# A change to a kernel

A Trainium2 kernel in raw Bass. Each change is traced through the code before it is run; then its result is given, and at the end why.

## The inputs

From the reference program:

~~~python
kernel_name = 'mk_prb_d2_jaxref_r8_e65a12'
~~~

The reference program's inputs, by name, type and shape:

~~~text
L0_attn_hidden_states: float32 [4, 256, 256]
L0_attn_q_a_w: float32 [192, 256]
L0_attn_q_a_ln_w: float32 [192]
L0_attn_q_a_ln_b: float32 [192]
L0_attn_q_b_w: float32 [2048, 192]
L0_attn_q_rope_w: float32 [1024, 192]
L0_attn_kv_a_w: float32 [128, 256]
L0_attn_kv_a_ln_w: float32 [64]
L0_attn_kv_a_ln_b: float32 [64]
L0_attn_kv_b_w: float32 [4096, 64]
L0_attn_o_w: float32 [256, 2048]
L0_ffn_w_norm: float32 [256]
L0_ffn_w_router: float32 [256, 32]
L0_ffn_w_gate: float32 [32, 256, 176]
L0_ffn_w_up: float32 [32, 256, 176]
L0_ffn_w_down: float32 [32, 176, 256]
L0_ffn_sw_gate: float32 [256, 704]
L0_ffn_sw_up: float32 [256, 704]
L0_ffn_sw_down: float32 [704, 256]
L0_ffn_w_shared_gate: float32 [256, 1]
L1_attn_Wq: float32 [256, 256]
L1_attn_Wk: float32 [256, 256]
L1_attn_Wv: float32 [256, 256]
L1_attn_Wo: float32 [256, 256]
L1_attn_o_norm_w: float32 [16]
L1_ffn_Wg: float32 [8, 256]
L1_ffn_W1: float32 [896, 256]
L1_ffn_W2: float32 [256, 896]
L1_ffn_W3: float32 [896, 256]
L1_ffn_A1: float32 [8, 32, 256]
L1_ffn_B1: float32 [8, 896, 32]
L1_ffn_A2: float32 [8, 32, 896]
L1_ffn_B2: float32 [8, 256, 32]
L1_ffn_A3: float32 [8, 32, 256]
L1_ffn_B3: float32 [8, 896, 32]
~~~

## The kernel

This version passes the check below. Parts that the changes do not touch are left out, as marked.

~~~python
from contextlib import ExitStack
import numpy as np
import concourse.bass as bass
from concourse import mybir
F32 = mybir.dt.float32
BF16 = mybir.dt.bfloat16
U32 = mybir.dt.uint32
ALU = mybir.AluOpType
ACT = mybir.ActivationFunctionType
AX = mybir.AxisListType
P = 128
B, S, D = 4, 256, 256
TOK = B * S
NT = TOK // P
QT = S // P
KD = D // P
H0, QL, KVL, DN, DR, DV = 16, 192, 64, 128, 64, 128
PAIRS = H0 // 2
UNITS = 2 * B
LATW = QL + KVL + 2 * DR
E0, TOPK0, F0, FS, CAP = 32, 4, 176, 704, 128
FH = F0 // 2
NF = -(-FS // P)
SETS = 2
EPP = 5
LOOPED = PAIRS - 2
TURNS = {(0, 0): 0, (1, 2): 1, (3, 1): 2, (4, 2): 3, (6, 1): 4}
GATES = {(0, 2): 0, (2, 1): 1, (4, 0): 2, (5, 2): 3, (7, 1): 4}
HIDDEN = {(0, 2): 0, (2, 1): 1, (4, 1): 2, (5, 2): 3, (7, 1): 4}
FIRST_ROWS, FIRST_GATE, FIRST_HIDDEN = (6, 1), (7, 1), (7, 1)
# ... lines 31 to 33 left out
NB = S // CHUNK
GROUPS = 8
HG = H1 // 2
F1, E1, R1 = 896, 8, 32
ER = E1 * R1
NF1 = F1 // P
CH = 512
BIG = 1e30
HUGE = 3e38
def columns(spec):
    at, out = 0, {}
    for name, n in spec:
        out[name] = (at, n)
        at += n
    return out, at
CF, CF_N = columns([("ident", P), ("q_even", S), ("q_odd", S), ("q_sin", S), ("k_cos", QT * DR), ("k_sin", QT * DR),
# ... lines 50 to 52 left out
CB, CB_N = columns([("ident", P), ("before", P), ("ones", P), ("causal", P)])
BC, BC_N = columns([("lat_w", QL + KVL), ("lat_b", QL + KVL), ("w_norm", D), ("o_norm", D1)])
SMALL = 2304
REGIONS = (SMALL, 4 * NT * D, 17920, 8448, 9728)
SB_COLS = CF_N + BC_N + NT * D + sum(REGIONS)
def tables():
    cf = np.zeros((P, CF_N), np.float32)
    cb = np.zeros((P, CB_N), np.float32)
    def put(name, a):
        at, n = CF[name]
        cf[:, at:at + n] = np.asarray(a, np.float32).reshape(P, n)
    def putb(name, a):
        at, n = CB[name]
        cb[:, at:at + n] = a
# ... lines 67 to 80 left out
    put("iota", np.tile(np.arange(E0), (P, 1)))
    inv1 = (1.0 / np.float32(10000.0) ** (np.arange(0, D1, 2).astype(np.float32) / np.float32(D1))).astype(np.float32)
# ... lines 83 to 88 left out
    def rows(a):
        return np.repeat(a.reshape(QT, P, 1, NB), H1, 2).transpose(1, 0, 2, 3)
# ... lines 91 to 93 left out
    put("later", np.tile(NB - 1 - np.arange(NB), (P, 1)))
# ... lines 95 to 97 left out
    put("slot_expert", np.tile(np.arange(ER) // R1, (P, 1)))
# ... lines 99 to 105 left out
def lay_out(a):
    f = {k: np.asarray(v) for k, v in a.items()}
    def tiles(w):
        return w.reshape(-1, P, w.shape[1]).transpose(1, 0, 2)
    def rep(*v):
        return np.tile(np.concatenate(v)[None, :], (P, 1))
    def swap(w):
        return np.concatenate([w[..., DR // 2:, :], w[..., :DR // 2, :]], -2)
# ... lines 114 to 146 left out
class Strip:
    def __init__(self, whole, at, n):
        self.whole, self.at, self.end = whole, at, at + n
    def take(self, *shape):
        n = int(np.prod(shape))
        assert self.at + n <= self.end, "the strip is full"
        ap = self.whole[:, self.at:self.at + n]
        self.at += n
        if len(shape) == 2:
            return ap.rearrange("p (a b) -> p a b", b=shape[1])
        if len(shape) == 3:
            return ap.rearrange("p (a b c) -> p a b c", b=shape[1], c=shape[2])
        return ap
    def take_b(self, *shape):
        n = int(np.prod(shape))
        ap = self.take(n // 2).bitcast(BF16)
        if len(shape) == 2:
            return ap.rearrange("p (a b) -> p a b", b=shape[1])
        if len(shape) == 3:
            return ap.rearrange("p (a b c) -> p a b c", b=shape[1], c=shape[2])
        return ap
def along(ap, *dims):
    for at, n in dims:
        ap = ap.unsqueeze(at)
        shape = list(ap.shape)
        shape[at] = n
        ap = ap.broadcast_to(shape)
    return ap
def at_least(eng, sem, n):
    if not isinstance(n, int) or n > 0:
        eng.wait_ge(sem, n)
def program(nc, t, y):
    ctx = ExitStack()
    with ctx:
        def sem(name):
            return ctx.enter_context(nc.semaphore(name))
        sb = ctx.enter_context(nc.sbuf_tensor("sb", [P, SB_COLS], F32))
        cb = ctx.enter_context(nc.sbuf_tensor("cb", [P, CB_N], BF16))
        bank = [ctx.enter_context(nc.psum_tensor(f"bank{i}", [P, 512], F32)) for i in range(8)]
        whole = Strip(sb, 0, SB_COLS)
        cf = whole.take(CF_N)
        rows = whole.take(BC_N)
        acc = whole.take(NT, D)
        small = whole.take(SMALL)
        region1 = whole.take(4 * NT * D)
        region2 = whole.take(17920)
        region3 = whole.take(8448)
        region4 = whole.take(9728)
        def strip(region):
            return Strip(region, 0, region.shape[1])
        def table(name, *shape):
            at, n = CF[name]
            ap = cf[:, at:at + n]
            if len(shape) == 2:
                return ap.rearrange("p (a b) -> p a b", b=shape[1])
            return ap
        def row(name):
            at, n = BC[name]
            return rows[:, at:at + n]
        def tableb(name):
            at, n = CB[name]
            return cb[:, at:at + n]
        ident, identb = table("ident"), tableb("ident")
        sm = Strip(small, 0, SMALL)
        stats = sm.take(NT, 6)
        mv = sm.take(NT, 2)
# ... lines 213 to 226 left out
        picked = strip(region1).take(NT * TOPK0, D)
        r2 = strip(region2)
        lat = r2.take(NT, LATW)
        w_lat = r2.take(KD, LATW)
# ... lines 231 to 235 left out
        zeros = small[:, SMALL - D:SMALL]
        r2 = strip(region2)
        qb = [r2.take(2, TOK) for _ in range(2)]
        q_tmp = r2.take(CH)
# ... lines 240 to 242 left out
        w_vo = r2.take(PAIRS, D)
        r3 = strip(region3)
        xe = r3.take(SETS, D)
        w_gu = [r3.take(KD, 2 * F0) for _ in range(SETS)]
        w_dn = [r3.take(2, D) for _ in range(SETS)]
        xeT = [r3.take(KD, P) for _ in range(2)]
        e_act, e_gu, e_hid = r3.take(2, 2, P), r3.take(2, 2, P), r3.take(2, 2, P)
        ye = r3.take(SETS, D)
        r4 = strip(region4)
        w_pair = [r4.take(2 * QL + 2 * 3 * KVL + 2 * D) for _ in range(2)]
# ... lines 253 to 269 left out
        logit1, expo1, prob1 = sm.take(NT, E1), sm.take(NT, E1), sm.take(NT, E1)
        max1, sum1, inv1 = sm.take(NT), sm.take(NT), sm.take(NT)
        top1, top1_at, chosen1 = sm.take(NT, 8), sm.take(NT, 8).bitcast(U32), sm.take(NT, 2)
        share = sm.take(NT, 2)
        bias_g = sm.take(2, QT, HG * NB)
        o_var, o_sd, o_inv = sm.take(NT, H1), sm.take(NT, H1), sm.take(NT, H1)
        assert sm.at <= SMALL - D
        r1 = strip(region1)
        x1T = r1.take(KD, TOK)
        qkT = r1.take(4, TOK)
        v_tok = r1.take(NT, D)
        r1 = Strip(region1, KD * TOK, 4 * TOK + NT * D)
        w2, a2, b2 = r1.take(NF1, D), r1.take(NF1, ER), r1.take(2, D)
        oT = r1.take(KD, TOK)
        xn1 = strip(region2).take(NT, D)
        r2 = strip(region2)
        am_first = [r2.take(2, TOK) for _ in range(2)]
        am_step = [r2.take(2, TOK) for _ in range(2)]
        phase = r2.at
        r2.take(NT * D)
        qk_tok = r2.take(NT, 2 * D)
        rope_tmp = r2.take(2, 2, 2 * D)
        kmean = r2.take(KD, B, H1 * NB)
        kblock = r2.take(KD, B * NB)
        r2 = Strip(region2, phase, NT * D)
        expert_of = [r2.take_b(NT, ER) for _ in range(2)]
        first_maskT = Strip(region2, phase + 7936, TOK).take_b(2, TOK)
        r2 = Strip(region2, phase, region2.shape[1] - phase)
        q_head = [r2.take(HG, S) for _ in range(2)]
        masked = r2.take(4, 3 * P)
        probs1 = r2.take(4, 3 * P)
        probs1T = r2.take(2, 3 * P)
        r2 = Strip(region2, phase, region2.shape[1] - phase)
        h_first = r2.take(NF1, CH)
        h_both = r2.take(NF1, CH)
        f_act, f_hid = r2.take(2, CH), r2.take(2, CH)
        squares = h_both.rearrange("p f n -> p (f n)")[:, 0:NT * D].rearrange("p (t h d) -> p (t h) d", h=H1, d=D1)
        r3 = strip(region3)
        w_qkvg = r3.take(KD, 3 * D + E1)
        w_o1, a13, w13 = r3.take(KD, D), r3.take(KD, 2 * ER), r3.take(KD, 2 * F1)
        rank = r3.take(NT, H1 * NB)
        share_rep = r3.take(4, P)
        r3 = strip(region3)
        am2, am2_tmp = r3.take(2, CH), r3.take(CH)
        r4 = strip(region4)
        b13 = r4.take(2, 2 * F1)
        second_maskT, step_maskT = r4.take_b(2, TOK), r4.take_b(2, TOK)
        shareT = r4.take(2, TOK)
        o_tok = r4.take(NT, D)
        r4 = strip(region4)
        score_blk = r4.take(NT * H1, NB)
        beats_first = [r4.take_b(QT * H1, NB - d) for d in range(1, NB)]
        beats_rest = [r4.take_b((NT - QT) * H1, NB - d) for d in range(1, NB)]
        assert r4.at <= 2 * 2 * F1
        buf = nc.dram_tensor("expert_in", [E0 * CAP, D], F32).ap()
        res = nc.dram_tensor("expert_out", [E0 * CAP, D], F32).ap()
        x_in = [sem(f"x_in{i}") for i in range(4)]
        cf_in, cb_in, rows_in, lat_in, route_in = (sem(n) for n in ("cf_in", "cb_in", "rows_in", "lat_in", "route_in"))
        up_in, down_in, zero_set, zero_in = (sem(n) for n in ("up_in", "down_in", "zero_set", "zero_in"))
        ln_stats, ln_mv, ln_var, ln_sd, ln_rstd = (sem(n) for n in ("ln_stats", "ln_mv", "ln_var", "ln_sd", "ln_rstd"))
        xn_done, ms_step, ms_var, ms_sd, ms_inv, x2_done = (
            sem(n) for n in ("xn_done", "ms_step", "ms_var", "ms_sd", "ms_inv", "x2_done"))
        acc_done = sem("acc_done")
        turned, turned_out = sem("turned"), sem("turned_out")
        lat_mm, lat_out, logit_mm = sem("lat_mm"), sem("lat_out"), sem("logit_mm")
        lat_st, lat_ag, lat_vr, lat_sdev, lat_rs, lat_norm, lat_scaled, lat_rope, lat_done = (
# ... lines 336 to 358 left out
        qkv_mm, rope_mul, rope_add, v_out, qkT_mm, qkT_out = (
            sem(n) for n in ("qkv_mm", "rope_mul", "rope_add", "v_out", "qkT_mm", "qkT_out"))
        kmean_set, kmean_done, blk_mm, blk_step = (sem(n) for n in ("kmean_set", "kmean_done", "blk_mm", "blk_step"))
        blk_beats, blk_count, rest_beats, rest_count = (
            sem(n) for n in ("blk_beats", "blk_count", "rest_beats", "rest_count"))
        r1_step, r1_sub, r1_exp, r1_own, r1_share = (sem(n) for n in ("r1_step", "r1_sub", "r1_exp", "r1_own", "r1_share"))
        fill_mm, fill_out, step_mask, low_rank = (sem(n) for n in ("fill_mm", "fill_out", "step_mask", "low_rank"))
        bl_q, bl_bias, bl_s, bl_min, bl_exp, bl_inv, bl_t, bl_tout, bl_v, bl_o = (
            sem(n) for n in ("bl_q", "bl_bias", "bl_s", "bl_min", "bl_exp", "bl_inv", "bl_t", "bl_tout", "bl_v", "bl_o"))
# ... lines 368 to 371 left out
        def fills():
            out = [("low", j, h, c) for j in range(2) for h in range(2) for c in range(TOK // CH)]
            out += [("mask", k, h, c) for k in range(2) for h in range(2) for c in range(TOK // CH)]
            return out + [("share", k, 0, c) for k in range(2) for c in range(TOK // CH)]
        def turn_bank(g):
            return g % 4 if g < 8 else (2 if g < 12 else 6) + g % 2
        def uses():
            out = [(0, 0)]
            for f in range(1, NF1):
                out += [(f, 0), (f - 1, 1)]
            return out + [(NF1 - 1, 1)]
        first_heads, rest_heads = slice(0, QT * H1), slice(QT * H1, NT * H1)
        def compare(eng, heads, beats, step):
            for d in range(1, NB):
                eng.tensor_tensor(beats[d - 1], score_blk[:, heads, 0:NB - d], score_blk[:, heads, d:NB], ALU.is_ge)\
                    .then_inc(step, 1)
        def count(eng, heads, beats, step, n):
            ranks = rank.rearrange("p t (h n) -> p (t h) n", n=NB)[:, heads, :]
            for d in range(1, NB):
                eng.tensor_tensor(ranks[:, :, d:NB], ranks[:, :, d:NB], beats[d - 1], ALU.add).then_inc(step, 1)
                eng.wait_ge(step, n + 2 * d - 1)
                eng.tensor_tensor(ranks[:, :, 0:NB - d], ranks[:, :, 0:NB - d], beats[d - 1], ALU.subtract)\
                    .then_inc(step, 1)
                eng.wait_ge(step, n + 2 * d)
        block = ctx.enter_context(nc.Block())
        @block.sync
        def _(sp):
# ... lines 399 to 408 left out
            def expert_gate_up(e, s):
                sp.dma_start(w_gu[s], t["w_gate_up"][bass.ds(e, 1)].rearrange("o p k n -> p (o k) n"))\
                    .then_inc(ew_in[s], 16)
            def expert_down(e, s):
                sp.dma_start(w_dn[s][0:FH], t["w_down"][bass.ds(e, 1)].rearrange("o p k n -> p (o k) n"))\
                    .then_inc(ed_in[s], 16)
            def expert_rows(e, s):
                sp.dma_start(xe[:, s, :], buf[bass.ds(e * CAP, CAP), :]).then_inc(eb_in[s], 16)
# ... lines 417 to 419 left out
            sp.wait_ge(zero_set, 1)
            sp.dma_start(buf.rearrange("(r p) d -> p r d", p=P), along(zeros, (1, E0))).then_inc(zero_in, 16)
            def pair_weights(p, i):
                half = [w_eff[i][:, k, :].rearrange("p (g c) -> p g c", g=2)[:, :, DR:3 * DR] for k in range(2)]
                rope = t["w_rope"][bass.ds(p, 1)].rearrange("o l g c -> l (o g) c")
                sp.dma_start(w_pair[i], t["w_pair"][bass.ds(p, 1)].rearrange("o p n -> p (o n)")).then_inc(pair_in[i], 16)
                sp.dma_start(half[0], rope[0:P]).then_inc(pair_in[i], 16)
                sp.dma_start(half[1][0:QL - P], rope[P:QL]).then_inc(pair_in[i], 16)
# ... lines 428 to 434 left out
            def next_experts(base, odd):
                for j in range(EPP):
                    e, s = base + j, (odd + j) % SETS
                    sp.wait_ge(ex_g, e + 1)
                    expert_rows(e + SETS, s)
                    expert_gate_up(e + SETS, s)
                    sp.wait_ge(ex_done, e + 1)
                    expert_down(e + SETS, s)
# ... lines 443 to 469 left out
        def _(pool):
# ... lines 471 to 499 left out
            pool.wait_ge(op_mm, NT)
            pool.memset(kmean, 0.0).then_inc(kmean_set, 1)
            for i in range(NT):
                pool.wait_ge(rope_mul, 3 * i + 3)
# ... lines 504 to 516 left out
        def _(act):
# ... lines 518 to 521 left out
            def turned_copy(g, dst):
                act.wait_ge(turned, g + 1)
                act.activation(dst[:, :, (g % 4) * 2 * P:(g % 4 + 1) * 2 * P],
                               bank[turn_bank(g)][:, :].rearrange("p (k n) -> p k n", k=KD), ACT.Copy)\
                    .then_inc(turned_out, 1)
# ... lines 527 to 544 left out
            def expert_tanh(e, s):
                act.wait_ge(ex_g, e + 1)
                act.activation(e_act[0:FH, s], bank[1][0:FH, 0:2 * P].rearrange("p (f n) -> p f n", f=2), ACT.Tanh,
                               scale=0.5).then_inc(ex_act, 1)
            def experts_in(u, base, odd, count=EPP):
                for place in range(3):
                    j = GATES.get((u, place), count)
                    if j < count:
                        expert_tanh(base + j + 1, (odd + j + 1) % 2)
            def unit(p, u):
                g = UNITS * p + u
                copy_probsT(act, g - 3, (u - 3) % 4)
                act.wait_ge(at_min, g + 1)
                at_least(act, at_t, g - 3)
                for q in range(QT):
                    act.activation(probs[:, u % 4, q, :], bank[3 + u % 2][:, q * S:(q + 1) * S], ACT.Exp, scale=-1.0,
                                   bias=row_min[:, u % 4, q:q + 1], accum_out=row_sum[:, u % 4, q:q + 1])\
                        .then_inc(at_exp, 1)
            def copy_probsT(act, g, slot):
                if isinstance(g, int) and g < 0:
                    return
                act.wait_ge(at_t, g + 1)
                at_least(act, at_pv, g - 1)
                act.activation(probsT[:, slot % 2], bank[5 + slot % 2][:, :].rearrange("p (a b) -> p a b", a=QT), ACT.Copy)\
                    .then_inc(at_tout, 1)
# ... lines 570 to 583 left out
            for i in range(NT):
                act.wait_ge(ln_mv, NT + i + 1)
                act.activation(sd[:, i:i + 1], mv[:, i, 1:2], ACT.Sqrt, bias=table("eps_norm")).then_inc(l1_sd, 1)
                if i in (3, 5, 7):
                    turned_copy(8 + (i - 3) // 2, x1T)
# ... lines 589 to 601 left out
            for n, (what, j, h, c) in enumerate(fills()):
                act.wait_ge(fill_mm, n + 1)
                cols = slice(c * CH, (c + 1) * CH)
                dst = {"low": am_step[j][:, h, cols], "mask": (first_maskT, second_maskT)[j][:, h, cols],
                       "share": shareT[:, j, cols]}[what]
                act.activation(dst, bank[4 + n % 4][:, :], ACT.Copy).then_inc(fill_out, 1)
            def unit1(g, u):
                copy_probs1T(g - 2, (u - 2) % HG)
                act.wait_ge(bl_min, 2 * g + 2)
                at_least(act, bl_t, g - 3)
                at_least(act, bl_inv, g - 3)
                for q, (a, b) in enumerate(((0, P), (P, 3 * P))):
                    act.activation(probs1[:, u % 4, a:b], masked[:, u % 4, a:b], ACT.Exp, scale=-1.0,
                                   bias=row_min[:, u % 4, q:q + 1], accum_out=row_sum[:, u % 4, q:q + 1])\
                        .then_inc(bl_exp, 1)
            def copy_probs1T(g, u):
                if isinstance(g, int) and g < 0:
                    return
                act.wait_ge(bl_t, g + 1)
                at_least(act, bl_v, g - 1)
                act.activation(probs1T[:, u % 2, :], bank[5 + u % 2][:, 0:3 * P], ACT.Copy).then_inc(bl_tout, 1)
# ... lines 623 to 647 left out
        def _(dve):
# ... lines 649 to 654 left out
            dve.wait_ge(ln_mv, NT)
            dve.tensor_scalar(var, mv[:, :, 1], 1e-5, None, ALU.add).then_inc(ln_var, 1)
            dve.wait_ge(ln_sd, 1)
            dve.reciprocal(rstd, sd).then_inc(ln_rstd, 1)
            dve.wait_ge(ln_rstd, 1)
            dve.tensor_tensor(ms, mv[:, :, 1], rstd, ALU.mult).then_inc(ms_step, 1)
            for i in range(NT):
# ... lines 662 to 666 left out
                if i == 1:
                    dve.wait_ge(ms_step, 2)
                    dve.tensor_scalar(ms, ms, 1e-6, None, ALU.add).then_inc(ms_var, 1)
            dve.wait_ge(ms_sd, 1)
            dve.reciprocal(rrms, sd2).then_inc(ms_inv, 1)
# ... lines 672 to 684 left out
            dve.wait_ge(lat_ag, 2 * NT)
            dve.tensor_scalar(lat_var, lat_mv[:, :, 1], 1e-5, None, ALU.add).then_inc(lat_vr, 1)
            scores = [bank[6 + i][:, :].rearrange("p (t n) -> p t n", t=4) for i in range(2)]
            for i in range(2):
                dve.wait_ge(logit_mm, 4 * i + 4)
                dve.tensor_reduce(route_max[:, 4 * i:4 * i + 4], scores[i][:, :, 0:E0], AX.X, ALU.max).then_inc(rt_max, 1)
            for i in range(2):
                dve.wait_ge(rt_max, i + 1)
                dve.tensor_tensor(logit[:, 4 * i:4 * i + 4, :], scores[i][:, :, 0:E0],
                                  along(route_max[:, 4 * i:4 * i + 4], (2, E0)), ALU.subtract).then_inc(rt_sub, 1)
                dve.tensor_copy(gate_z[:, 4 * i:4 * i + 4], scores[i][:, :, E0]).then_inc(rt_sub, 1)
            dve.wait_ge(lat_sdev, 1)
# ... lines 697 to 720 left out
            dve.tensor_reduce(route_sum, expo, AX.X, ALU.add).then_inc(rt_step, 1)
            dve.tensor_scalar(gate1, gate_e, 1.0, None, ALU.add).then_inc(rt_step, 1)
            dve.wait_ge(rt_step, 2)
            dve.reciprocal(route_inv, route_sum).then_inc(rt_step, 1)
            dve.reciprocal(gate, gate1).then_inc(rt_step, 1)
            dve.wait_ge(rt_step, 4)
            dve.tensor_tensor(prob, expo, along(route_inv, (2, E0)), ALU.mult).then_inc(rt_step, 1)
            dve.wait_ge(rt_step, 5)
            for i in range(NT):
# ... lines 730 to 751 left out
            pos = bank[6][:, 0:NT * E0].rearrange("p (t e) -> p t e", e=E0)
            dve.tensor_tensor(onehot, onehot, along(pos, (2, TOPK0)), ALU.mult).then_inc(rt_step, 1)
            n = 9 + 2 * NT
            dve.wait_ge(rt_step, n)
            dve.tensor_reduce(place4, flat, AX.X, ALU.add).then_inc(rt_step, 1)
            dve.wait_ge(rt_step, n + 1)
            dve.tensor_scalar(over, place4, CAP - 0.5, None, ALU.is_gt).then_inc(rt_step, 1)
            dve.tensor_scalar(clipped, place4, CAP - 1.0, None, ALU.min).then_inc(rt_step, 1)
            dve.wait_ge(rt_step, n + 3)
            dve.scalar_tensor_tensor(source_f, chosen_flat, float(CAP), clipped, ALU.mult, ALU.add).then_inc(rt_step, 1)
# ... lines 762 to 777 left out
            def rows_out(s):
                dve.tensor_copy(xeT[s], bank[1][:, 0:KD * P].rearrange("p (k n) -> p k n", k=KD)).then_inc(ex_tout, 1)
            def results_out(e, s, rows):
                dve.wait_ge(ex_done, e + 1)
                dve.wait_ge(ye_free, e + 1)
                dve.tensor_copy(ye[:, s, :], bank[1][:, KD * P:KD * P + D]).then_inc(ex_y, 1)
                if rows:
                    rows_out(1 - s)
            def hidden(e, s):
                dve.wait_ge(ex_act, e + 1)
                gate_up = bank[1][0:FH, :].rearrange("p (j f n) -> p j f n", j=2, f=2)
                dve.scalar_tensor_tensor(e_gu[0:FH, s], e_act[0:FH, s], 1.0, gate_up[:, 0], ALU.add, ALU.mult)\
                    .then_inc(ex_gu, 1)
                dve.wait_ge(ex_gu, e + 1)
                dve.scalar_tensor_tensor(e_hid[0:FH, s], e_gu[0:FH, s], 0.5, gate_up[:, 1], ALU.mult, ALU.mult)\
                    .then_inc(ex_h, 1)
            def experts_in(u, place, base, odd, count=EPP):
                j = TURNS.get((u, place), EPP)
                if j <= count and j < EPP:
                    results_out(base + j, (odd + j) % 2, j < count)
                j = HIDDEN.get((u, place), count)
                if j < count:
                    hidden(base + j + 1, (odd + j + 1) % 2)
            def effective_qk(p, i):
                dve.wait_ge(at_m, 2 * p + 1)
                at_least(dve, at_q, 6 * (p - 1))
                m = bank[0][:, :].rearrange("p (h k n) -> p h k n", h=2, k=2)
                for h, a in ((0, 0), (1, 3 * DR)):
                    dve.tensor_copy(w_eff[i][:, 0, a:a + DR], m[:, h, 0, 0:KVL])
                    ins = dve.tensor_copy(w_eff[i][0:QL - P, 1, a:a + DR], m[0:QL - P, h, 1, 0:KVL])
                ins.then_inc(at_eff, 1)
            def effective_vo(p, where):
                dve.wait_ge(at_m, 2 * p + 2)
                for h in range(2):
                    rows_h = slice(h * KVL, (h + 1) * KVL)
                    ins = dve.tensor_copy(w_vo[rows_h, bass.ds(p, 1), :], where[rows_h, h * D:(h + 1) * D].unsqueeze(1))
                ins.then_inc(at_eff, 1)
            def queries(p, m, i, where):
# ... lines 816 to 821 left out
                dve.tensor_tensor(dst.rearrange("p (b s) -> p b s", s=S),
                                  where[:, :].rearrange("p (b s) -> p b s", s=S),
                                  along(table(name), (1, CH // S)), ALU.mult).then_inc(at_qrope, 1)
                if j == 2:
                    dve.wait_ge(at_qrope, 6 * p + m + 1)
# ... lines 827 to 830 left out
            def minimum(g, u):
                dve.wait_ge(at_s, g + 1)
                at_least(dve, at_exp, 2 * g - 6)
                dve.tensor_reduce(row_min[:, u % 4, :], bank[3 + u % 2][:, :].rearrange("p (q n) -> p q n", q=QT),
                                  AX.X, ALU.min).then_inc(at_min, 1)
            def normalise(g, u):
                dve.wait_ge(at_exp, 2 * g + 2)
                dve.reciprocal(row_inv[:, u % 4, :], row_sum[:, u % 4, :]).then_inc(at_inv, 1)
                dve.wait_ge(at_inv, g + 1)
                for q in range(QT):
                    ins = dve.tensor_scalar(probs[:, u % 4, q, :], probs[:, u % 4, q, :], row_inv[:, u % 4, q:q + 1], None,
                                            ALU.mult)
                ins.then_inc(at_norm, 1)
            def context(g, p, u):
                dve.wait_ge(at_pv, g + 1)
                b, h = u // 2, u % 2
                dve.tensor_copy(ctxT[h * KVL:(h + 1) * KVL, bass.ds(p, 1), b * S:(b + 1) * S],
                                bank[2 + 5 * h][0:KVL, 0:S].unsqueeze(1)).then_inc(at_ctx, 1)
# ... lines 849 to 866 left out
            def first_expert(u, place):
                if (u, place) == FIRST_ROWS:
                    dve.wait_ge(ex_t, 1)
                    rows_out(0)
                if (u, place) == FIRST_HIDDEN:
                    hidden(0, 0)
# ... lines 873 to 882 left out
            G = PAIRS * UNITS
# ... lines 884 to 887 left out
            def normal1(i):
                dve.wait_ge(l1_sd, i + 1)
                dve.reciprocal(rstd[:, i:i + 1], sd[:, i:i + 1]).then_inc(ln_rstd, 1)
                dve.wait_ge(ln_rstd, i + 2)
                dve.tensor_scalar(xn1[:, i, :], acc[:, i, :], mv[:, i, 0:1], rstd[:, i:i + 1], ALU.subtract, ALU.mult)\
                    .then_inc(xn_done, 1)
# ... lines 894 to 911 left out
            for i in range(NT):
                dve.wait_ge(qkv_mm, i + 1)
                at_least(dve, rope_add, i - 1)
                src = bank[4 + 2 * (i % 2)][:, :].rearrange("p (h d) -> p h d", d=D1)
                cos_t = table("cos1", QT, D1)[:, i % QT, :]
                sin_t = table("sin1", QT, D1)[:, i % QT, :]
                by_cos = rope_tmp[:, i % 2, 0, :].rearrange("p (h d) -> p h d", d=D1)
                by_sin = rope_tmp[:, i % 2, 1, :].rearrange("p (h d) -> p h d", d=D1)
                half = D1 // 2
                dve.tensor_tensor(by_cos, src, along(cos_t, (1, 2 * H1)), ALU.mult).then_inc(rope_mul, 1)
                dve.tensor_tensor(by_sin[:, :, 0:half], src[:, :, half:D1], along(sin_t[:, 0:half], (1, 2 * H1)), ALU.mult)\
                    .then_inc(rope_mul, 1)
                dve.tensor_tensor(by_sin[:, :, half:D1], src[:, :, 0:half], along(sin_t[:, half:D1], (1, 2 * H1)), ALU.mult)\
                    .then_inc(rope_mul, 1)
            dve.wait_ge(v_out, NT)
            dve.tensor_reduce(max1, logit1, AX.X, ALU.max).then_inc(r1_step, 1)
            dve.wait_ge(r1_step, 1)
            dve.tensor_tensor(logit1, logit1, along(max1, (2, E1)), ALU.subtract).then_inc(r1_sub, 1)
            dve.wait_ge(qkT_out, NT)
            dve.tensor_reduce(kblock, qkT[:, 2:4, :].rearrange("p k (n c) -> p k n c", c=CHUNK), AX.X, ALU.add)\
                .then_inc(kmean_done, 1)
            dve.wait_ge(kmean_done, 1)
            dve.wait_ge(kmean_set, 1)
            for k in range(KD):
                for h in range(HG):
                    at = (k * HG + h) * NB
                    dve.tensor_scalar(kmean[:, k, :, at:at + NB], kblock[:, k, :].rearrange("p (b n) -> p b n", n=NB),
                                      table("head_mean")[:, h:h + 1], None, ALU.mult).then_inc(kmean_done, 1)
            dve.wait_ge(r1_exp, 1)
            dve.tensor_reduce(sum1, expo1, AX.X, ALU.add).then_inc(r1_step, 1)
            dve.wait_ge(r1_step, 2)
            dve.reciprocal(inv1, sum1).then_inc(r1_step, 1)
            dve.wait_ge(r1_step, 3)
            dve.tensor_tensor(prob1, expo1, along(inv1, (2, E1)), ALU.mult).then_inc(r1_step, 1)
            dve.wait_ge(r1_step, 4)
            for i in range(NT):
                dve.max(top1[:, i, :], prob1[:, i, :]).then_inc(r1_step, 1)
            for i in range(NT):
                dve.wait_ge(r1_step, 5 + i)
                dve.max_index(top1_at[:, i, :], top1[:, i, :], prob1[:, i, :]).then_inc(r1_step, 1)
            dve.wait_ge(r1_step, 4 + 2 * NT)
            dve.tensor_copy(chosen1, top1_at[:, :, 0:2]).then_inc(r1_step, 1)
            dve.tensor_tensor(sum1, top1[:, :, 0], top1[:, :, 1], ALU.add).then_inc(r1_step, 1)
            dve.wait_ge(r1_step, 6 + 2 * NT)
            dve.reciprocal(inv1, sum1).then_inc(r1_step, 1)
            g_b = score_blk.rearrange("p (b n) m -> p b (n m)", b=B)
            for i in range(2):
                dve.wait_ge(blk_mm, 4 * i + 4)
                dve.tensor_tensor(g_b[:, 2 * i:2 * i + 2, :], bank[i][:, :].rearrange("p (b n) -> p b n", b=2),
                                  along(table("keep"), (1, 2)), ALU.mult).then_inc(blk_step, 1)
            dve.tensor_copy(rank.rearrange("p t (h n) -> p (t h) n", n=NB), along(table("later"), (1, NT * H1))).then_inc(blk_step, 1)
            dve.wait_ge(blk_step, 2)
            dve.tensor_tensor(g_b, g_b, along(table("force"), (1, B)), ALU.add).then_inc(blk_step, 1)
            dve.wait_ge(blk_step, 4)
            compare(dve, rest_heads, beats_rest, rest_beats)
            compare(dve, first_heads, beats_first, blk_beats)
            for k in range(2):
                for i in range(NT):
                    dve.tensor_scalar(expert_of[k][:, i, :], table("slot_expert"), chosen1[:, i, k:k + 1], None,
                                      ALU.is_equal).then_inc(r1_own, 1)
            dve.wait_ge(r1_step, 7 + 2 * NT)
            dve.tensor_tensor(share, top1[:, :, 0:2], along(inv1, (2, 2)), ALU.mult).then_inc(r1_step, 1)
            dve.wait_ge(r1_step, 8 + 2 * NT)
            for n in range(2 * NT):
                k, i = n // NT, n % NT
                if n >= 4:
                    dve.wait_ge(fill_mm, 16 + n // 4)
                dve.tensor_scalar(share_rep[:, n % 4, :], table("ones"), share[:, i, k:k + 1], None, ALU.mult)\
                    .then_inc(r1_share, 1)
            dve.wait_ge(blk_beats, NB - 1)
            count(dve, first_heads, beats_first, blk_count, 0)
            def own_queries(G, b, k, u):
                at_least(dve, bl_s, HG * (G - 1))
                dve.tensor_scalar(q_head[k][:, u, :], qkT[:, k, bass.ds(b * S, S)], table("head_scale")[:, u:u + 1], None,
                                  ALU.mult).then_inc(bl_q, 1)
            def own_bias(G, b, k):
                at_least(dve, bl_min, 2 * HG * (G - 1))
                if not (isinstance(b, int) and b == 0):
                    dve.wait_ge(rest_count, 2 * (NB - 1))
                half = slice(k * HG * NB, (k + 1) * HG * NB)
                dve.tensor_scalar(bias_g[:, k], rank[:, bass.ds(QT * b, QT), half], TOPK1 - 0.5, BIG, ALU.is_gt, ALU.mult)\
                    .then_inc(bl_bias, 1)
                dve.wait_ge(bl_bias, 2 * G + 1)
                dve.tensor_tensor(bias_g[:, k], bias_g[:, k],
                                  table("future").rearrange("p (q n) -> p q n", q=QT)[:, :, half], ALU.max)\
                    .then_inc(bl_bias, 1)
            def masked_minimum(g, G, k, u, meanwhile):
                dve.wait_ge(bl_s, g + 1)
                dve.wait_ge(bl_bias, 2 * G + 2)
                at_least(dve, bl_exp, 2 * g - 6)
                meanwhile()
                for q, (a, b) in enumerate(((0, P), (P, 3 * P))):
                    n = (b - a) // CHUNK
                    dve.tensor_tensor_reduce(
                        masked[:, u % 4, a:b].rearrange("p (n c) -> p n c", c=CHUNK),
                        bank[3 + u % 2][:, a:b].rearrange("p (n c) -> p n c", c=CHUNK),
                        along(bias_g[:, k, q, u * NB:u * NB + n], (2, CHUNK)), 1.0, HUGE, ALU.add, ALU.min,
                        row_min[:, u % 4, q:q + 1]).then_inc(bl_min, 1)
            def inverse(g, u):
                dve.wait_ge(bl_exp, 2 * g + 2)
                at_least(dve, bl_o, g - 3)
                dve.reciprocal(row_inv[:, u % 4, :], row_sum[:, u % 4, :]).then_inc(bl_inv, 1)
            def head_out(g, b, k, u):
                dve.wait_ge(bl_v, g + 1)
                dve.wait_ge(bl_inv, g + 1)
                h = (k * HG + u) * D1
                dve.tensor_tensor(o_tok[:, bass.ds(QT * b, QT), h:h + D1],
                                  bank[2 + 5 * (u % 2)][:, 0:2 * P].rearrange("p (q n) -> p q n", q=QT)[:, :, u * D1:(u + 1) * D1],
                                  along(row_inv[:, u % 4, :], (2, D1)), ALU.mult).then_inc(bl_o, 1)
            def group(G, b, k, before, after):
                if after is not None:
                    own_bias(G + 1, after, 1 - k)
                for u in range(HG):
                    g = HG * G + u
                    masked_minimum(g, G, k, u, lambda: own_queries(G + 1, after, 1 - k, u) if after is not None else None)
                    if u >= 4:
                        head_out(g - 4, b, k, u - 4)
                    elif before is not None:
                        head_out(g - 4, before, 1 - k, u + 4)
                    if u >= 2 or before is not None:
                        inverse(g - 2, (u - 2) % HG)
            own_bias(0, 0, 0)
            for u in range(HG):
                own_queries(0, 0, 0, u)
            group(0, 0, 0, None, 0)
            with dve.Fori(0, GROUPS // 2 - 1) as i:
                group(2 * i + 1, i, 1, i, i + 1)
                group(2 * i + 2, i + 1, 0, i, i + 1)
            group(GROUPS - 1, B - 1, 1, B - 1, None)
            G = GROUPS * HG
            inverse(G - 2, HG - 2)
# ... lines 1043 to 1053 left out
            dve.wait_ge(on_step, 3)
            dve.tensor_tensor(o_heads, o_heads, along(o_inv_f, (2, D1)), ALU.mult).then_inc(on_step, 1)
            dve.wait_ge(on_step, 4)
            dve.tensor_tensor(o_heads, o_heads, along(row("o_norm"), (1, NT * H1)), ALU.mult).then_inc(on_done, 2)
            m = 0
            for c in range(TOK // CH):
# ... lines 1060 to 1090 left out
        def _(pe):
            def turn(g, src, ready):
                pe.wait_ge(ready, 2 * (g % 4) + 2)
                at_least(pe, turned_out, g - 3)
                for k in range(KD):
                    for i in range(2):
                        mm = pe.transpose(bank[g % 4][:, (2 * k + i) * P:(2 * k + i + 1) * P],
                                          src[:, 2 * (g % 4) + i, k * P:(k + 1) * P], ident)
                mm.then_inc(turned, 1)
# ... lines 1100 to 1119 left out
            def shared_up(u):
                f, c = u // 2, u % 2
                at_least(pe, sh_act, 2 * u - 2)
                for j in range(2):
                    for k in range(KD):
                        mm = pe.matmul(bank[2 * (u % 2) + j][:, :],
                                       sw_up[:, k, (j * NF + f) * P:(j * NF + f + 1) * P],
                                       x2T[:, k, c * CH:(c + 1) * CH], start=(k == 0), stop=(k == KD - 1))
                mm.then_inc(sh_mm, 1)
            def latents_turn(i):
                at_least(pe, latT_out, 2 * i - 2)
                dst = bank[4 + i % 2][:, :].rearrange("p (a n) -> p a n", a=4)
                pe.transpose(dst[:, 0, :], lat[:, i, 0:P], ident)
                pe.transpose(dst[:, 1, :], kv_tok[:, i, 0:2 * KVL], ident)
                pe.transpose(dst[:, 2, :], kv_tok[:, i, KVL:3 * KVL], ident)
                pe.transpose(dst[0:QL - P, 3, :], lat[:, i, P:QL], ident).then_inc(latT_mm, 1)
            pe.wait_ge(up_in, 16)
            for u in range(2 * NF):
# ... lines 1138 to 1161 left out
            def rows_turn(s, before):
                pe.wait_ge(eb_in[s], 16 * before + 16)
                for k in range(KD):
                    mm = pe.transpose(bank[1][:, k * P:(k + 1) * P], xe[:, s, k * P:(k + 1) * P], ident)
                return mm
            def gate_up(e, s, before):
                pe.wait_ge(ex_tout, e + 1)
                pe.wait_ge(ew_in[s], 16 * before + 16)
                for j in range(4):
                    for k in range(KD):
                        mm = pe.matmul(bank[1][0:FH, j * P:(j + 1) * P], w_gu[s][:, k, j * FH:(j + 1) * FH],
                                       xeT[s][:, k, :], start=(k == 0), stop=(k == KD - 1))
                mm.then_inc(ex_g, 1)
            def down(e, s, before):
                pe.wait_ge(ed_in[s], 16 * before + 16)
                for f in range(2):
                    mm = pe.matmul(bank[1][:, KD * P:KD * P + D], e_hid[0:FH, s, f, :], w_dn[s][0:FH, f, :],
                                   start=(f == 0), stop=(f == 1))
                mm.then_inc(ex_done, 1)
            def experts_in(u, place, base, before, odd, count=EPP):
                j = TURNS.get((u, place), EPP)
                if j <= count and j < EPP:
                    pe.wait_ge(ex_h, base + j + 1)
                    if j < count:
                        rows_turn((odd + j + 1) % 2, before + (odd + j + 1) // 2)
                    down(base + j, (odd + j) % 2, before + (odd + j) // 2)
                j = GATES.get((u, place), count)
                if j < count:
                    gate_up(base + j + 1, (odd + j + 1) % 2, before + (odd + j + 1) // 2)
            def first_expert(u, place):
                if (u, place) == FIRST_ROWS:
                    rows_turn(0, 0).then_inc(ex_t, 1)
                if (u, place) == FIRST_GATE:
                    gate_up(0, 0, 0)
            def merge_qk(p, i, turn_):
                pe.wait_ge(pair_in[i], 48 * turn_ + 48)
                at_least(pe, at_qrope, 6 * p)
                for h in range(2):
                    for k, n in ((0, P), (1, QL - P)):
                        mm = pe.matmul(bank[0][0:n, (2 * h + k) * P:(2 * h + k + 1) * P], w_q[i][:, h, k * P:k * P + n],
                                       w_vk[i][:, h, KVL:3 * KVL], start=True, stop=True)
                mm.then_inc(at_m, 1)
            def merge_vo(p, i, where):
                for h in range(2):
                    mm = pe.matmul(where[:, h * D:(h + 1) * D], w_vk[i][:, h, h * KVL:h * KVL + 2 * KVL], w_o[i][:, h, :],
                                   start=True, stop=True)
                mm.then_inc(at_m, 1)
            def project(p, m, i, where):
                c, part = m // 3, (2, 0, 1)[m % 3]
                for k in range(2):
                    mm = pe.matmul(where[:, :], w_eff[i][:, k, part * P:(part + 1) * P],
                                   qk[:, 3 * k, c * CH:(c + 1) * CH], start=(k == 0), stop=(k == 1))
                mm.then_inc(at_q, 1)
            def scores(g, p, u, i):
                b, h = u // 2, u % 2
                pe.wait_ge(at_qe, 4 * p + 2 * (b // 2) + 2)
                at_least(pe, at_exp, 2 * g - 2)
                for q in range(QT):
                    mm = pe.matmul(bank[3 + u % 2][:, q * S:(q + 1) * S],
                                   qb[i][:, h, b * S + q * P:b * S + (q + 1) * P], qk[:, 1 + h, b * S:(b + 1) * S],
                                   start=True, stop=True)
                mm.then_inc(at_s, 1)
            def probs_turn(g, u):
                pe.wait_ge(at_norm, g + 1)
                at_least(pe, at_tout, g - 1)
                dst = bank[5 + u % 2][:, :].rearrange("p (k n) -> p k n", k=QT)
                for k in range(QT):
                    for q in range(QT):
                        mm = pe.transpose(dst[:, k, q * P:(q + 1) * P], probs[:, u % 4, q, k * P:(k + 1) * P], ident)
                mm.then_inc(at_t, 1)
            def values(g, u):
                b, h = u // 2, u % 2
                pe.wait_ge(at_tout, g + 1)
                at_least(pe, at_ctx, g - 1)
                for k in range(QT):
                    mm = pe.matmul(bank[2 + 5 * h][0:KVL, 0:S], kv_tok[:, QT * b + k, 0:KVL],
                                   probsT[:, u % 2, k, :], start=(k == 0), stop=(k == QT - 1))
                mm.then_inc(at_pv, 1)
# ... lines 1240 to 1276 left out
            G = PAIRS * UNITS
# ... lines 1278 to 1282 left out
            def turn1(g, src, ready, n):
                pe.wait_ge(ready, n)
                at_least(pe, turned_out, g - 1)
                for k in range(KD):
                    for i in range(2):
                        mm = pe.transpose(bank[turn_bank(g)][:, (2 * k + i) * P:(2 * k + i + 1) * P],
                                          src[:, 2 * (g % 4) + i, k * P:(k + 1) * P], ident)
                mm.then_inc(turned, 1)
            for i in range(NT):
# ... lines 1292 to 1297 left out
                if i in (3, 5, 7):
                    g = 8 + (i - 3) // 2
                    turn1(g, xn1, xn_done, NT + 2 * (g % 4) + 2)
            pe.wait_ge(op_add, NT)
            pe.wait_ge(w3_in, 64)
            for i in range(NT):
                if i == 4:
                    turn1(11, xn1, xn_done, 2 * NT)
                pe.wait_ge(turned_out, 9 + i // 2)
                at_least(pe, rope_mul, 3 * (i - 1))
                at_least(pe, v_out, i - 1)
                for part, (a, b) in enumerate(((0, 2 * D), (2 * D, 3 * D + E1))):
                    for k in range(KD):
                        mm = pe.matmul(bank[4 + 2 * (i % 2) + part][:, 0:b - a], x1T[:, k, i * P:(i + 1) * P],
                                       w_qkvg[:, k, a:b], start=(k == 0), stop=(k == KD - 1))
                mm.then_inc(qkv_mm, 1)
            for i in range(NT):
                pe.wait_ge(rope_add, i + 1)
                at_least(pe, qkT_out, i - 3)
                for j in range(4):
                    mm = pe.transpose(bank[i % 4][:, j * P:(j + 1) * P], qk_tok[:, i, j * P:(j + 1) * P], ident)
                mm.then_inc(qkT_mm, 1)
            pe.wait_ge(rope_mul, 3 * NT)
            pe.wait_ge(v_out, NT)
            pe.wait_ge(kmean_done, 1 + KD * HG)
            for i in range(NT):
                for k in range(KD):
                    mm = pe.matmul(bank[i // 4][:, (i % 4) * P:(i % 4 + 1) * P], qkT[:, k, i * P:(i + 1) * P],
                                   kmean[:, k, i // QT, :], start=(k == 0), stop=(k == KD - 1))
                mm.then_inc(blk_mm, 1)
            for n, (what, j, h, c) in enumerate(fills()):
                at_least(pe, fill_out, n - 3)
                dst = bank[4 + n % 4]
                if what == "low":
                    for k in range(KD):
                        mm = pe.matmul(dst[:, :], a13[:, k, j * ER + h * P:j * ER + (h + 1) * P],
                                       x1T[:, k, c * CH:(c + 1) * CH], start=(k == 0), stop=(k == KD - 1))
                elif what == "mask":
                    pe.wait_ge(r1_own, NT * j + 4 * c + 4)
                    for i in range(4):
                        mm = pe.matmul(dst[:, i * P:(i + 1) * P], expert_of[j][:, 4 * c + i, h * P:(h + 1) * P], identb,
                                       start=True, stop=True)
                else:
                    pe.wait_ge(r1_share, 4 * (n - 16) + 4)
                    for i in range(4):
                        mm = pe.transpose(dst[:, i * P:(i + 1) * P], share_rep[:, i, :], ident)
                mm.then_inc(fill_mm, 1)
            def scores1(g, b, k, u):
                pe.wait_ge(bl_q, g + 1)
                at_least(pe, bl_min, 2 * g - 2)
                dst = bank[3 + u % 2]
                keys = qkT[:, 2 + k, bass.ds(b * S, S)]
                pe.matmul(dst[:, 0:P], q_head[k][:, u, 0:P], qkT[:, 2 + k, bass.ds(b * S, P)], start=True, stop=False,
                          skip_group_check=True)
                pe.matmul(dst[:, 0:P], identb, tableb("causal"), start=False, stop=True, skip_group_check=True)
                pe.matmul(dst[:, P:3 * P], q_head[k][:, u, P:S], keys, start=True, stop=False, skip_group_check=True)
                pe.matmul(dst[:, 2 * P:3 * P], identb, tableb("causal"), start=False, stop=True, skip_group_check=True)\
                    .then_inc(bl_s, 1)
            def probs1_turn(g, u):
                pe.wait_ge(bl_exp, 2 * g + 2)
                at_least(pe, bl_tout, g - 1)
                for j in range(3):
                    mm = pe.transpose(bank[5 + u % 2][:, j * P:(j + 1) * P], probs1[:, u % 4, j * P:(j + 1) * P], ident)
                mm.then_inc(bl_t, 1)
            def values1(g, b, k, u):
                pe.wait_ge(bl_tout, g + 1)
                at_least(pe, bl_o, g - 1)
                dst = bank[2 + 5 * (u % 2)]
                v = [v_tok[:, bass.ds(QT * b + j, 1), k * P:(k + 1) * P].rearrange("p o n -> p (o n)") for j in range(QT)]
                pe.matmul(dst[:, 0:P], probs1T[:, u % 2, 0:P], v[0], start=True, stop=True)
                pe.matmul(dst[:, P:2 * P], probs1T[:, u % 2, P:2 * P], v[0], start=True, stop=False)
                pe.matmul(dst[:, P:2 * P], probs1T[:, u % 2, 2 * P:3 * P], v[1], start=False, stop=True).then_inc(bl_v, 1)
            def group(G, b, k, before):
                for u in range(HG):
                    g = HG * G + u
                    scores1(g, b, k, u)
                    if u >= 2:
                        probs1_turn(g - 2, u - 2)
                    elif before is not None:
                        probs1_turn(g - 2, u + HG - 2)
                    if u >= 3:
                        values1(g - 3, b, k, u - 3)
                    elif before is not None:
                        values1(g - 3, before, 1 - k, u + HG - 3)
            pe.wait_ge(fill_out, len(fills()))
            group(0, 0, 0, None)
            with pe.Fori(0, GROUPS // 2 - 1) as i:
                group(2 * i + 1, i, 1, i)
                group(2 * i + 2, i + 1, 0, i)
            group(GROUPS - 1, B - 1, 1, B - 1)
            G = GROUPS * HG
# ... lines 1389 to 1393 left out
            def hidden1(f, c, m):
                at_least(pe, f_h, m)
                for j in range(2):
                    dst, a = bank[2 * (f % 3) + j], j * F1 + f * P
                    for k in range(KD):
                        pe.matmul(dst[:, :], w13[:, k, a:a + P], x1T[:, k, c * CH:(c + 1) * CH], start=(k == 0), stop=False,
                                  skip_group_check=True)
                    for h in range(2):
                        mm = pe.matmul(dst[:, :], b13[:, h, a:a + P], am_first[j][:, h, c * CH:(c + 1) * CH],
                                       start=False, stop=(h == 1), skip_group_check=True)
                mm.then_inc(f_mm, 1)
            def hidden2(f, c, m):
                pe.wait_ge(f_h, m)
                for j in range(2):
                    dst, a = bank[2 * (f % 3) + j], j * F1 + f * P
                    for h in range(2):
                        mm = pe.matmul(dst[:, :], b13[:, h, a:a + P], am_step[j][:, h, c * CH:(c + 1) * CH],
                                       start=False, stop=(h == 1), skip_group_check=True)
                mm.then_inc(f_mm, 1)
# ... lines 1413 to 1452 left out
def kernel(**inputs):
    import concourse.bacc as bacc
    from concourse.bass_utils import run_bass_kernel_spmd
    arrays = lay_out(inputs)
    nc = bacc.Bacc("TRN2", target_bir_lowering=False, num_devices=1)
    t = {name: nc.dram_tensor(f"in_{name}", a.shape, mybir.dt.from_np(a.dtype), kind="ExternalInput").ap()
         for name, a in arrays.items()}
    y = nc.dram_tensor("out", (TOK, D), F32, kind="ExternalOutput").ap()
    program(nc, t, y)
    r = run_bass_kernel_spmd(nc, [{f"in_{name}": a for name, a in arrays.items()}], core_ids=[0])
    return r.results[0]["out"].reshape(B, S, D)
~~~

## The check

Each version is built for the chip and then run in the instruction-level simulator with its race detector on. The run must end, and the outputs must be finite and agree with the reference within bounds. A version can fail by a data race, a semaphore race, a deadlock, NaN or inf, wrong values, a read of memory that it has not written, or a refusal by the build. The simulator fills memory that was never written with NaN and refuses most reads of bytes that still belong to an earlier tile.

## Change 1, to the kernel above

~~~diff
--- before.py
+++ after.py
@@ -293,6 +293,7 @@
         kblock = r2.take(KD, B * NB)
         r2 = Strip(region2, phase, NT * D)
         expert_of = [r2.take_b(NT, ER) for _ in range(2)]
+        share_rep = Strip(region2, phase + NT * D, 2 * NT * P).take(2 * NT, P)
         first_maskT = Strip(region2, phase + 7936, TOK).take_b(2, TOK)
         r2 = Strip(region2, phase, region2.shape[1] - phase)
         q_head = [r2.take(HG, S) for _ in range(2)]
@@ -308,7 +309,6 @@
         w_qkvg = r3.take(KD, 3 * D + E1)
         w_o1, a13, w13 = r3.take(KD, D), r3.take(KD, 2 * ER), r3.take(KD, 2 * F1)
         rank = r3.take(NT, H1 * NB)
-        share_rep = r3.take(4, P)
         r3 = strip(region3)
         am2, am2_tmp = r3.take(2, CH), r3.take(CH)
         r4 = strip(region4)
@@ -954,6 +954,17 @@
             dve.tensor_tensor(sum1, top1[:, :, 0], top1[:, :, 1], ALU.add).then_inc(r1_step, 1)
             dve.wait_ge(r1_step, 6 + 2 * NT)
             dve.reciprocal(inv1, sum1).then_inc(r1_step, 1)
+            for k in range(2):
+                for i in range(NT):
+                    dve.tensor_scalar(expert_of[k][:, i, :], table("slot_expert"), chosen1[:, i, k:k + 1], None,
+                                      ALU.is_equal).then_inc(r1_own, 1)
+            dve.wait_ge(r1_step, 7 + 2 * NT)
+            dve.tensor_tensor(share, top1[:, :, 0:2], along(inv1, (2, 2)), ALU.mult).then_inc(r1_step, 1)
+            dve.wait_ge(r1_step, 8 + 2 * NT)
+            for n in range(2 * NT):
+                k, i = n // NT, n % NT
+                dve.tensor_scalar(share_rep[:, n, :], table("ones"), share[:, i, k:k + 1], None, ALU.mult)\
+                    .then_inc(r1_share, 1)
             g_b = score_blk.rearrange("p (b n) m -> p b (n m)", b=B)
             for i in range(2):
                 dve.wait_ge(blk_mm, 4 * i + 4)
@@ -965,19 +976,6 @@
             dve.wait_ge(blk_step, 4)
             compare(dve, rest_heads, beats_rest, rest_beats)
             compare(dve, first_heads, beats_first, blk_beats)
-            for k in range(2):
-                for i in range(NT):
-                    dve.tensor_scalar(expert_of[k][:, i, :], table("slot_expert"), chosen1[:, i, k:k + 1], None,
-                                      ALU.is_equal).then_inc(r1_own, 1)
-            dve.wait_ge(r1_step, 7 + 2 * NT)
-            dve.tensor_tensor(share, top1[:, :, 0:2], along(inv1, (2, 2)), ALU.mult).then_inc(r1_step, 1)
-            dve.wait_ge(r1_step, 8 + 2 * NT)
-            for n in range(2 * NT):
-                k, i = n // NT, n % NT
-                if n >= 4:
-                    dve.wait_ge(fill_mm, 16 + n // 4)
-                dve.tensor_scalar(share_rep[:, n % 4, :], table("ones"), share[:, i, k:k + 1], None, ALU.mult)\
-                    .then_inc(r1_share, 1)
             dve.wait_ge(blk_beats, NB - 1)
             count(dve, first_heads, beats_first, blk_count, 0)
             def own_queries(G, b, k, u):
@@ -1319,13 +1317,14 @@
                 mm.then_inc(qkT_mm, 1)
             pe.wait_ge(rope_mul, 3 * NT)
             pe.wait_ge(v_out, NT)
-            pe.wait_ge(kmean_done, 1 + KD * HG)
-            for i in range(NT):
-                for k in range(KD):
-                    mm = pe.matmul(bank[i // 4][:, (i % 4) * P:(i % 4 + 1) * P], qkT[:, k, i * P:(i + 1) * P],
-                                   kmean[:, k, i // QT, :], start=(k == 0), stop=(k == KD - 1))
-                mm.then_inc(blk_mm, 1)
             for n, (what, j, h, c) in enumerate(fills()):
+                if n == 4:
+                    pe.wait_ge(kmean_done, 1 + KD * HG)
+                    for i in range(NT):
+                        for k in range(KD):
+                            mm = pe.matmul(bank[i // 4][:, (i % 4) * P:(i % 4 + 1) * P], qkT[:, k, i * P:(i + 1) * P],
+                                           kmean[:, k, i // QT, :], start=(k == 0), stop=(k == KD - 1))
+                        mm.then_inc(blk_mm, 1)
                 at_least(pe, fill_out, n - 3)
                 dst = bank[4 + n % 4]
                 if what == "low":
@@ -1340,7 +1339,7 @@
                 else:
                     pe.wait_ge(r1_share, 4 * (n - 16) + 4)
                     for i in range(4):
-                        mm = pe.transpose(dst[:, i * P:(i + 1) * P], share_rep[:, i, :], ident)
+                        mm = pe.transpose(dst[:, i * P:(i + 1) * P], share_rep[:, 4 * (n - 16) + i, :], ident)
                 mm.then_inc(fill_mm, 1)
             def scores1(g, b, k, u):
                 pe.wait_ge(bl_q, g + 1)
~~~

### Trace

1. The diff, hunk by hunk.
 - Hunk 1: `share_rep` becomes `Strip(region2, phase + NT * D, 2 * NT * P).take(2 * NT, P)`, sixteen slots in region2.
 - Hunk 2: the four-slot `share_rep` of region3 goes.
 - Hunk 3: on DVE, the `expert_of` writes (`r1_own`), `share` and sixteen `share_rep` writes (`r1_share`) move ahead of the `blk_mm` waits.
 - Hunk 4: their old copy goes, and with it `dve.wait_ge(fill_mm, 16 + n // 4)`.
 - Hunk 5: on PE, the block-score matmuls (banks 0 and 1, `blk_mm`) with their `kmean_done` wait move inside the fill loop, at n == 4.
 - Hunk 6: the share transposes read slot `4 * (n - 16) + i`.

2. Addresses in region2, in fp32 columns. `am_first` and `am_step` take 4096 each, so phase = 8192. The reserve is 8192..10240, `qk_tok` (8 x 512) 10240..14336, and `rope_tmp` 14336..16384. From `(k * HG + h) * NB`, the 128-row uses and the `u + 4` indexing, HG = 8 and NB = 8, so `kmean` is 1024 columns at 16384..17408 and `kblock` is 64 more. `expert_of[0]` is 8192..9216 and `expert_of[1]` 9216..10240. The new `share_rep` is 10240..12288, inside the 17920 of the region. `first_maskT` is 16128..17152. In the attention phase `q_head[0]` (8 x 256) is 8192..10240, `q_head[1]` 10240..12288, `masked` ends at 13824, `probs1` at 15360 and `probs1T` at 16128.

3. Does the new `share_rep` overwrite live `qk_tok` rows 0..3? Their reader is the PE transpose that increments `qkT_mm`. DVE has passed `dve.wait_ge(qkT_out, NT)` before `kblock`, well ahead of the moved code, and the copies counted there take the transposes' banks. The copy lines are left out, but both printed uses treat the count as one per i. That wait closes it.

4. Are the `r1_step` counts still right? Max 1, sum 2, inverse 3, `prob1` 4, eight `max` to 12, eight `max_index` to 20, `chosen1` 21, `sum1` 22. `wait_ge(r1_step, 6 + 2 * NT)` is 22, so `chosen1` is complete before `expert_of` reads it. `inv1` makes 23, the wait for 23 precedes `share`, which makes 24, and the wait for 24 precedes `share_rep`. Every read-after-write in the moved group has its wait.

5. Slots of `share_rep`: at n = 16, PE waits `r1_share` >= 4 and reads slots 0..3. At n = 17 it waits for 8 and reads 4..7; at n = 19 for 16 and reads 12..15. The writer fills slot n = 0..15 in order, one use each, so no reuse wait is needed for `share_rep` itself. The operands are SBUF fp32 as before.

6. PE order. Fills 0..3 are "low", in banks 4..7, and need `x1T` and `a13`; the `rope_mul` and `v_out` waits that free banks 4..7 remain ahead of the loop. At n = 4 PE waits `kmean_done` >= 1 + 16 = 17, and DVE issues 1 + 2 * 8 = 17. DVE got there behind `qkT_out` >= NT, so banks 0 and 1 are free of the qk transposes. Is `first_maskT`, which lies over `kmean`, written too early? It is written by ACT for fills 8..11 after `fill_mm` >= 9, and the `kmean` matmuls precede fill 4 on PE. The Trainium skill's TensorE page says matmuls start and complete in program order, so that closes.

7. Can the new order deadlock? Fills 0..3 need nothing from the moved DVE code. DVE waits `blk_mm` >= 4, then 8, which PE gives after fill 3 and `kmean_done`; DVE has issued `kmean_done` earlier. Mask fills wait `r1_own` up to 16, which DVE now issues before it waits for `blk_mm`. ACT's `r1_exp` needs `r1_sub`, issued before `kblock`. No cycle in the printed lines.

8. `q_head[1]` now lies over `share_rep`. Its first write is `own_queries(1, 0, 1, 0)` inside `masked_minimum(0, ...)`, after `dve.wait_ge(bl_s, g + 1)` with g = 0. `bl_s` is incremented by `scores1`, which follows all fills on PE. Every share transpose is complete by then, so this overlap closes.

9. `q_head[0]` lies over both `expert_of` tiles. Its first writes are `own_queries(0, 0, 0, u)` for u = 0..7, called before `group(0, ...)`. `at_least(dve, bl_s, HG * (G - 1))` is at_least of -8 at G = 0, so no wait is issued. What makes DVE wait for the PE mask fills that read `expert_of`?
 - In the old code the share loop waited `fill_mm` >= 17, 18 and 19 for n = 4..15. Nineteen fills complete includes fills 8..15, the mask fills, so the later `q_head[0]` write was ordered.
 - The new loop has no `fill_mm` wait.

10. The DVE waits that remain between the `expert_of` writes and `own_queries(0, 0, 0, 0)`: `r1_step` 23 and 24 (its own), `blk_mm` 4 and 8, `blk_step` 2 and 4 (its own), `blk_beats` NB - 1 (raised by `compare(dve, first_heads, ...)` on DVE), `blk_count` inside `count` (its own), and `bl_bias` >= 1 in `own_bias(0, 0, 0)`. `own_bias` skips `rest_count` at b == 0 and its `bl_min` bound is negative. The furthest point on PE known to DVE is `blk_mm` = 8, which now stands before fill 4. In the old order `blk_mm` stood before all the fills, so it never covered the mask fills either.

11. Follow the pair. PE at n = 8 executes `matmul(dst[...], expert_of[0][:, 0..3, 0:128], identb)`, reading columns from 8192 up; n = 12..15 read `expert_of[1]` from 9216 up. DVE writes `q_head[0][:, 0, :]` at 8192..8448, up to 10240 at u = 7. PE reaches n = 8 only after fills 4..7 and ACT's `fill_out` >= 5. DVE meanwhile runs the compares and the count. DVE is likely slower, so values may survive, but no semaphore connects the reads to the writes. `bl_q` goes the other way, DVE to PE.

12. Weighing. The moves of `share_rep`, the counts, the banks and the `kmean` overlap hold. The deleted `fill_mm` wait carried a second duty, protecting `expert_of` from `q_head[0]`, and nothing printed replaces it. The missing order exists on every schedule, whatever the timing, so the race detector should report a write-after-read race in region2 before any value is compared. The forecast is a data race between DVE's first query writes and PE's mask matmuls.

Verdict before the run: it fails with a data race (chance of passing: 6 in 100).

### Result

The version failed with a data race.

~~~text
RaceCondition: Single-core race (core 0)
WRITE(sb) without proper synchronization with prior op READ(sb) which is PE instruction #1417, but this WRITE is only synchronized with PE instructions through #1408.
Prior Instruction I-5758 :  PE Matmult wait:S[r1_own]>=4 out=[dt.float32@bank4_set:[[512, 128], [1, 128]]] in=[dt.bfloat16@cb_set:[[512, 128], [1, 128]], dt.bfloat16@sb_set+47890:[[103698, 128], [1, 128]]] start_tensor_calc=True stop_tensor_calc=True tile_size=(128, 128) tile_position=(0, 0) 
Current Instruction I-3292 : DVE TensorScalarPtr out=[dt.float32@sb_set+23945:[[51849, 128], [1, 256]]] in=[dt.float32@sb_set+9609:[[51849, 128], [1, 256]], dt.float32@sb_set+2032:[[51849, 128], [1, 1]]] op0=AluOpType.mult reverse0=False op1=AluOpType.bypass reverse1=False apply_transpose=False is_tensor_scalar_addr=False is_scalar_tensor_tensor=False is_tensor_tensor_scan=False negate_second_output=False  update:S[bl_q]++1
~~~

## Trying a fix

Step 9 found it. PE #1417, waiting `r1_own` >= 4, is the first mask matmul. Its bf16 offset 47890 is twice the fp32 offset 23945 that DVE's `q_head[0]` write names. PE #1408 fits the last `blk_mm`. DVE must wait for sixteen fills before `own_queries`.

~~~diff
--- before.py
+++ after.py
@@ -1030,4 +1030,5 @@
                         inverse(g - 2, (u - 2) % HG)
             own_bias(0, 0, 0)
+            dve.wait_ge(fill_mm, 16)
             for u in range(HG):
                 own_queries(0, 0, 0, u)
~~~

Eight low and eight mask fills make 16, so the wait covers every read of both `expert_of` tiles before `q_head[0]` is written. Share fills read `share_rep`, which `bl_s` protects later. PE needs only `r1_own` and `fill_out` for those fills, and DVE has issued all sixteen `r1_own` increments, so no cycle shows in the printed lines. The old loop waited for 19. The remaining risk is a hidden overlap in lines left out. Chance of passing: 90 in 100.

The patched version passed the check.

The pass confirms that `dve.wait_ge(fill_mm, 16)` cures the fault and adds no deadlock. "PE needs only `r1_own` and `fill_out`" is false: at n == 4 PE also waits for `kmean_done`, which DVE has already raised. "DVE must wait" is too strong, since memory apart from `q_head[0]` would also do. The wait could stand before `count`. For u = 0..3 twelve fills would do, since those writes lie over `expert_of[0]` alone. The patched version was not run on a chip.

## Why change 1 failed

The Trainium skill's architecture overview gives the rule: engines synchronise only through semaphores, and unsynced concurrent access to the same memory is a real hazard.

In the kernel before the change, `dve.wait_ge(fill_mm, 16 + n // 4)` protected the masks as well as the reused slots.

On a chip, DVE could overwrite the masks before PE reads them; whether timing hides it is not run.

The trace in hindsight. The forecast before the run was right. Steps 9 and 10 decided it, and the message confirms both with the very pair of step 11. Step 2 inferred HG and NB, whose printed definitions rest on `H1` and `CHUNK`, which are left out; the message's start column and width fit the `q_head[0]` layout. Step 3 rested on the unprinted `qkT_out` copies. In step 11 the remark that DVE is likely slower is a guess, and the failure does not settle it for a chip. The patched version's pass shows in the simulator that the `share_rep` move and the new place of `blk_mm` hold together with the added wait.

To carry over. When a change drops or moves a wait, list every later access that the wait also ordered, on that engine and on engines that follow it through semaphores, and check that each one that conflicts with the awaited instructions is still ordered after them.
